# A change to a kernel

A Trainium2 kernel in raw Bass. Each change is traced through the code before it is run; then its result is given, and at the end why.

## The inputs

The reference program's inputs, by name, type and shape:

~~~text
x: float32 [2, 1024, 256]
cond_1024: float32 [2, 256]
L0_cond_weight: float32 [1, 256, 256, 1]
L0_ffn_weight: float32 [256, 256]
L0_ffn_aux_weight1: float32 [256, 256]
L0_ffn_aux_weight2: float32 [256, 256]
L0_ffn_bias: float32 [256]
L1_cond_Wq1: float32 [256, 256]
L1_cond_bq1: float32 [256]
L1_cond_Wq2: float32 [256, 256]
L1_cond_bq2: float32 [256]
L1_cond_Wk1: float32 [256, 256]
L1_cond_bk1: float32 [256]
L1_cond_Wk2: float32 [256, 256]
L1_cond_bk2: float32 [256]
L1_cond_Wv: float32 [512, 256]
L1_cond_bv: float32 [256]
L1_cond_alpha: float32 []
L1_ffn_clip_x: float32 [1]
L1_ffn_clip_down: float32 [1]
L1_ffn_w_gate: float32 [704, 256]
L1_ffn_w_up: float32 [704, 256]
L1_ffn_w_down: float32 [256, 704]
~~~

## The kernel

This version passes the check below. Parts that the changes do not touch are left out, as marked.

~~~python
import math
import struct
from contextlib import ExitStack
import concourse.bass as bass
from concourse import mybir
P = 128
B, L, D, I = 2, 1024, 256, 704
DC = D // P
NQ = L // D
TOK = B * L
NT = TOK // P
TPB = L // P
HALF = 512
NH = TOK // HALF
NG = NH
QP = 256
NP = TOK // QP
PPB = L // QP
IF = I // P
IREST = I - IF * P
IC = IF + 1
# ... lines 22 to 33 left out
assert 2 * IREST == P and DC == 2 and B == 2
def misc_schedule():
# ... lines 36 to 40 left out
    order = [after_scores[0], after_scores[1]]
    for g in range(2, NP):
        order.append(("out", g - 2))
        order += [t[g] for t in (after_scores, after_attend) if g in t]
    at_end = [("out", NP - 2), ("tile", 0), ("up", 1), ("tile", 1)]
    return after_scores, after_attend, at_end, order + at_end
def build_block(nc, x, cond, mix_w, l0_w, l0_a1, l0_a2, l0_bias, wq1, bq1, wq2, bq2, wk1, bk1, wk2, bk2,
# ... lines 48 to 50 left out
    def misc_reads(item):
        return sum(i[0] not in ("query",) for i in misc_order[:misc_at[item] + 1])
    units = [(i, tp * L) for tp in range(B) for i in range(IF)] + [(IF, 0)]
    NU = len(units)
# ... lines 55 to 57 left out
    NMAX = NU - 2
    def units_upto(u, on_pool):
        return sum((v in POOL_UNITS) == on_pool for v in range(u + 1))
    def sums(u):
        return 2 * (u + 1)
    pieces = [(0, 0, "dve", "dve"), (0, 1, "act", "act"), (0, 2, "dve", "pool"), (0, 3, "dve", "pool"),
              (0, 4, "act", "act"), (0, IF, "dve", "dve"),
              (1, 0, "dve", "pool"), (1, 1, "act", "act"), (1, 2, "dve", "pool"), (1, 3, "dve", "pool"),
              (1, 4, "act", "act"), (1, IF, "dve", "pool"),
              (2, 0, "dve", "pool"), (2, 1, "act", "act"), (2, 2, "dve", "pool"), (2, 3, "dve", "pool"),
# ... lines 68 to 78 stand in the diff
        return sum(low_half_on(i, j) == engine for i in range(g + 1) for j in range(4) if (i, j) <= (g, k))
    def rounded_upto(piece, engine):
        return sum(q[2] == engine for q in pieces[:pieces.index(piece) + 1])
    def widened_upto(piece, engine):
        return sum(q[3] == engine for q in pieces[:pieces.index(piece) + 1])
    with ExitStack() as ctx:
        def sb(name, shape, dt, scope=ctx):
            return scope.enter_context(nc.sbuf_tensor(name, shape, dt))
        def sem(name):
            return ctx.enter_context(nc.semaphore(name))
        ident = sb("ident", [P, P], F32)
        identb = sb("identb", [P, P], BF16)
        ones = sb("ones", [P, P], F32)
        rows = sb("rows", [16, P], F32)
# ... lines 93 to 104 left out
        downT = sb("downT", [P, IC, D], BF16)
        on_x = sb("on_x", [P, 2 * D + 2], F32)
        on_s = on_x[:, 0:2 * D].rearrange("p (t d) -> p t d", t=2)
        yrows = on_s[0:B * DC, 0, 0:P]
        tcol = sb("tcol", [P, NT], F32)
        amax = sb("amax", [P, NT], F32)
        hmax = sb("hmax", [P, NU], F32)
        wmax = sb("wmax", [P, 14], F32)
        wsc = sb("wsc", [P, 14], F32)
        winv = sb("winv", [P, 14], F32)
        gus = sb("gus", [P, 12], F32)
        spread = sb("spread", [P, P], F32)
# ... lines 117 to 124 stand in the diff
            cth = sb("cth", [P, 2, DC, HALF], F32R, scope)
            ctl = sb("ctl", [P, 2, DC, HALF], F32R, scope)
        outT = sb("outT", [P, DC, TOK], F32)
        with ExitStack() as scope:
            wl = sb("wl", [P, DC, D], F32, scope)
            diag = sb("diag", [P, B, DC, P], F32, scope)
# ... lines 131 to 138 left out
        wfT = x1T[:, NH - 1, :, D:2 * D]
        wa1T = a1
        wqT, wkT = wf, wl
        with ExitStack() as scope:
            wgn = sb("wgn", [P, IC, D], F32, scope)
            wun = sb("wun", [P, IC, D], F32, scope)
            wdn = sb("wdn", [P, DC, I], F32, scope)
            w8g = sb("w8g", [P, IC * D], BF16, scope)
        w8 = [w8g] + [wgn[:, k * IC // 2:(k + 1) * IC // 2, :].bitcast(BF16).rearrange("p a b -> p (a b)")
                      for k in range(2)]
        sb("hold_weights", [P, 2 * IC * D + DC * I + IC * D // 2], F32)
        with ExitStack() as scope:
            xh = sb("xh", [P, B, DC, NQ * D], F32R, scope)
            xl = sb("xl", [P, B, DC, NQ * D], F32R, scope)
            x1h = sb("x1h", [P, B, DC, L], F32R, scope)
            x1l = sb("x1l", [P, B, DC, L], F32R, scope)
            vh = sb("vh", [P, NT, VW], F32R, scope)
            vl = sb("vl", [P, NT, VW], F32R, scope)
            with ExitStack() as inner:
                wTh = sb("wTh", [P, B, DC, D], F32R, inner)
                wTl = sb("wTl", [P, B, DC, D], F32R, inner)
                mh = sb("mh", [P, DC, D], F32R, inner)
                ml = sb("ml", [P, DC, D], F32R, inner)
            with ExitStack() as inner:
                ptl = sb("ptl", [P, 2, TPB, QP], F32R, inner)
        pth = [pth0, xh[:, 1].rearrange("p c n -> p (c n)").rearrange("p (k q) -> p k q", k=TPB)]
        maxima = downT.rearrange("p i d -> p (i d)").bitcast(F32)
        kmax = maxima[:, 0:2 * QP].rearrange("p (h q) -> p h q", h=2)
        qmax = maxima[:, 2 * QP:3 * QP]
        with ExitStack() as scope:
            hid = sb("hid", [P, IF, TOK], F32, scope)
            hidr = sb("hidr", [P, L], F32, scope)
            hq = sb("hq", [P, IF, TOK], BF16, scope)
            hqr = sb("hqr", [P, L], BF16, scope)
            xq = sb("xq", [P, DC, TOK], BF16, scope)
            xi = sb("xi", [P, DC, TOK], I8, scope)
            hi8 = sb("hi8", [P, IF, TOK], I8, scope)
            hir = sb("hir", [P, L], I8, scope)
            sil = sb("sil", [P, 4, L], F32, scope)
            upc = sb("upc", [P, 2, L], F32, scope)
        ps = ctx.enter_context(nc.psum_tensor("ps", [P, 8, HALF], F32))
# ... lines 180 to 192 stand in the diff
        cs = {}
        at = 0
        for name, n in (("ycol", 4), ("y2", 4), ("s2", 4), ("rt", 4), ("r0", 4), ("t0", 4), ("dn", 4), ("ucol", 2), ("wbcol", 2),
                        ("qk0", 8), ("q1", 4), ("prod", 4), ("pz", 4), ("bb", 2), ("bb0", 1), ("za", 2), ("zn", 2), ("ea", 2), ("se", 2),
                        ("re", 2), ("nap", 2), ("coef", 2), ("xs", 8), ("xsum", 4), ("vx", 4), ("vc", 4),
                        ("rcol", 4), ("ew", 2), ("sg", 2), ("sg127", 2), ("mx", 2), ("m2", 2), ("nb", 2), ("ls", 4),
                        ("rl", 2), ("am", 1), ("sx", 1), ("ix", 1), ("hm", 1), ("hs", 1),
                        ("ih", 1), ("dsc", 2), ("junk", 1)):
            cs[name] = (at, n)
            at += n
        assert at <= 160
        def col(name, i=0, n=1):
            a = cs[name][0] + i
            return small[:, a:a + n]
# ... lines 207 to 246 left out
        am_ready, amT_ps = sem("am_ready"), sem("amT_ps")
        scales_ready = sem("scales_ready")
        ix_ready, xi_dve, xi_act = sem("ix_ready"), sem("xi_dve"), sem("xi_act")
        xq_dve, xq_act, xq_pool = sem("xq_dve"), sem("xq_act"), sem("xq_pool")
        gate_ps, up_ps, sil_ready, upc_ready = sem("gate_ps"), sem("up_ps"), sem("sil_ready"), sem("upc_ready")
# ... lines 252 to 264 stand in the diff
            return w.rearrange("(c p) n -> p c n", p=P)
        def x_rows(b, c):
            return x[b].rearrange("(c p q) f -> c p (q f)", p=P, q=NQ)[c]
        def half(n):
            return slice((n % 2) * HALF, (n % 2 + 1) * HALF)
        def hidden(u):
            i, t = units[u]
            return hid[:, i, t:t + L] if i < IF else hidr[:]
        def queries(t, g, k):
            return t[:, 0, k, (g // 2) % 2 * HALF + g % 2 * QP:(g // 2) % 2 * HALF + (g % 2 + 1) * QP]
        def query_group(t, g, c):
            return t[:, 0, c, half(g)]
        def piece_of(full, short, piece):
            n, i = piece[:2]
            s = slice(n * HALF, (n + 1) * HALF)
            return full[:, i, s] if i < IF else short[:, s]
        def x_piece(t, n, c):
            return t[:, c, n * HALF:(n + 1) * HALF]
# ... lines 283 to 287 left out
        def _(sp):
            sp.dma_start(wl[:], mix_w.rearrange("a (c p) n z -> p (a c) (n z)", p=P)).then_inc(ld_mix, 16)
            sp.dma_start(wf[:], square(l0_w)).then_inc(ld_wf, 16)
            sp.dma_start(a1[:], square(l0_a1)).then_inc(ld_a1, 16)
            sp.dma_start(a2[:], square(l0_a2)).then_inc(ld_a2, 16)
            for c in range(DC):
                sp.dma_start(xn[:, 0, c, half(1)], x_rows(0, c)[:, half(1)]).then_inc(ld_x0[1][c], 16)
            for c in range(DC):
                sp.dma_start(xn[:, 1, c, :], x_rows(1, c)).then_inc(ld_x1[c], 16)
            sp.dma_start(wq2s[:], square(wq2)).then_inc(ld_qk, 16)
            sp.dma_start(wk2s[:], square(wk2)).then_inc(ld_qk, 16)
            sp.dma_start(wq1s[:], square(wq1)).then_inc(ld_q1, 16)
            sp.dma_start(wk1s[:], square(wk1)).then_inc(ld_k1, 16)
            sp.wait_ge(yT_raw_ps, 1)
            for row, v in ((bq2_row, bq2), (bk2_row, bk2)):
                sp.dma_start(row, v.rearrange("(a d) -> a d", a=1).broadcast_to([P, D])).then_inc(ld_bias_rows, 16)
            sp.dma_start(wvf[:], wv.rearrange("(c p) n -> p c n", p=P)).then_inc(ld_v, 16)
            sp.wait_ge(g_ps, 1)
            sp.wait_ge(vec_ps, 1)
            sp.wait_ge(uw_ready, 2 * DC)
            for w, wn in ((w_gate, wgn), (w_up, wun)):
                sp.dma_start(wn[:, 0:IF, :], w[0:IF * P, :].rearrange("(c p) n -> p c n", p=P)).then_inc(ld_ffn, 16)
# ... lines 310 to 330 stand in the diff
            act.dma_start(yrows, cond.rearrange("b (c p) -> (b c) p", p=P)).then_inc(ld_y, 16)
            for c in range(DC):
                act.dma_start(xn[:, 0, c, half(0)], x_rows(0, c)[:, half(0)]).then_inc(ld_x0[0][c], 16)
            act.wait_ge(ones_ready, 1)
            act.activation(col("junk"), ones[:, 0:1], ACT.Sqrt)
            def copy(dst, src, ready):
                act.activation(dst, src, ACT.Copy).then_inc(ready, 1)
# ... lines 338 to 342 left out
            def x0_hi(h, cs=range(DC)):
                for c in cs:
                    act.wait_ge(ld_x0[h][c], 16)
                    copy(xh[:, 0, c, half(h)], xn[:, 0, c, half(h)], xh_ready)
            def x1_hi(c):
                act.wait_ge(ld_x1[c], 16)
                copy(xh[:, 1, c, :], xn[:, 1, c, :], xh_ready)
# ... lines 350 to 355 left out
            def mixed_hi(n, cs=range(DC)):
                for c in cs:
                    act.wait_ge(ct_ps, n * DC + c + 1)
                    copy(cth[:, n % 2, c, :], ps[:, c, :], cth_ready)
            def layer0_out(n, between=None):
                for c in range(DC):
                    act.wait_ge(h_ps, n * DC + c + 1)
                    act.activation(x1T[:, n, c, :], ps[:, 2 + c, :], ACT.Tanh,
# ... lines 364 to 366 left out
                for c in range(DC):
                    act.wait_ge(x1T_ready, n * DC + c + 1)
                    copy(x1h[:, n // 2, c, half(n)], x1T[:, n, c, :], x1h_ready)
            row_norms()
            act.wait_ge(wfT_ps, 1)
            copy(wfT, blocks(3), wfT_ready)
# ... lines 373 to 375 left out
            copy(wa1T[:], blocks(2), wa1T_ready)
# ... lines 377 to 379 left out
            copy(mh[:], blocks(3), mh_ready)
# ... lines 381 to 386 left out
            def turned_queries():
                act.wait_ge(qkT_ps, 1)
                copy(wqT[:], blocks(6), wqT_ready)
# ... lines 390 to 392 left out
            copy(gh[:], ps[:, 6, :], gh_ready)
            layer0_out(1)
            act.wait_ge(wv_ready, 2)
            for c in range(DC):
                copy(wvh[:, c, 0:D], wvf[:, DC + c, :], wv_ready)
# ... lines 398 to 402 left out
            for b in range(B):
# ... lines 404 to 410 left out
            def value_hi(v, bank):
                copy(vh[:, v, 0:D], ps[:, bank, 0:D], vh_ready)
            def softmax(g, between={}):
                for k in range(4):
# ... lines 415 to 420 left out
                    copy(pth[g % 2][:, 2 * k:2 * k + 2, :], prob[:, 2 * k:2 * k + 2, :], pth_ready)
                    if k in between:
                        between[k]()
            def out_hi(item):
                act.wait_ge(misc_ps, misc_at[item] + 1)
                kind, n = item
                g, tiles = (n, 2) if kind == "out" else (NP - 1, 1)
                at_token = g * QP + (0 if kind == "out" else n * P)
                src = ps[:, own_bank.get(item, MISC), 0:tiles * D].rearrange("p (t c q) -> p t c q", t=tiles, c=DC)
                dst = outT[:, :, at_token:at_token + tiles * P].rearrange("p c (t q) -> p c t q", t=tiles)
                copy(dst, src.rearrange("p t c q -> p c t q"), misc_used)
            def extra_read(item):
# ... lines 433 to 437 left out
                else:
                    src = ps[:, own_bank.get(item, MISC), :].bitcast(BF16)
                    kind, c = item
                    act.activation((gateT if kind == "gate" else upT)[:, c, :], src[:, 0:I],
# ... lines 442 to 446 left out
            def rank_rows():
                act.wait_ge(rrow_ps, 1)
                copy(flat(rrow), ps[:, MISC, :], rrow_ready)
# ... lines 450 to 465 left out
            copy(x_piece(xq, 0, 1), x_piece(xi, 0, 1), xq_act)
            act.wait_ge(xi_dve, 2)
            copy(x_piece(xq, 1, 0), x_piece(xi, 1, 0), xq_act)
            act.activation(x_piece(xi, 2, 0), x_piece(outT, 2, 0), ACT.Copy, scale=col("ix")).then_inc(xi_act, 1)
            act.wait_ge(scales_ready, 1)
            def silu(u, s=slice(0, L)):
                act.activation(sil[:, u % 4, s], flat(ps[:, 4 * (u % 2):4 * (u % 2) + 2, :])[:, s], ACT.Silu,
                               scale=gus[:, units[u][0]:units[u][0] + 1]).then_inc(sil_ready, 1)
            def up_copy(u):
                m, up_row = units_upto(u, True) - 1, IC + units[u][0]
# ... lines 476 to 480 left out
            for u in range(NU):
                if u == 0:
                    for a in range(2):
                        act.wait_ge(gate_ps, (1, sums(0))[a])
                        silu(0, slice(a * HALF, (a + 1) * HALF))
                    continue
                act.wait_ge(gate_ps, sums(u))
                if u >= 4:
                    act.wait_ge(*multiplied(u - 4))
# ... lines 490 to 520 stand in the diff
            def link(ins):
                steps[0] += 1
                ins.then_inc(dve_step, 1)
                dve.wait_ge(dve_step, steps[0])
            def low(dst, src, hi, ready):
                dve.tensor_tensor(dst, src, hi.bitcast(F32), ALU.subtract).then_inc(ready, 1)
            dve.memset(gateT[:, 0, 0:HALF].bitcast(F32), TWO_BF16_ONES).then_inc(warm_ready, 1)
# ... lines 528 to 537 left out
            dve.tensor_scalar(col("s2", 0, 4), ps[:, 2, 0:4], MIX_SCALE * MIX_SCALE, 1e-8, ALU.mult,
                              ALU.add).then_inc(s2_ready, 1)
# ... lines 540 to 544 left out
            dve.scalar_tensor_tensor(out=col("dn", 0, 4), in0=col("t0", 0, 4), scalar=1.5 * MIX_SCALE,
                                     in1=col("r0", 0, 4), op0=ALU.add, op1=ALU.mult).then_inc(dn_ready, 1)
            dve.wait_ge(dn_ready, 1)
            def row_scales(b):
                for o in range(DC):
                    dve.tensor_scalar(diag[:, b, o, :], ident[:], col("dn", o * B + b), None,
                                      ALU.mult).then_inc(diag_ready, 1)
            row_scales(0)
            for c in range(DC):
                dve.wait_ge(xh_ready, c + 1)
                low(xl[:, 0, c, half(0)], xn[:, 0, c, half(0)], xh[:, 0, c, half(0)], xl_dve)
# ... lines 556 to 571 left out
            def layer0_add(n):
                for c in range(DC):
                    dve.wait_ge(xT_ps, n * DC + c + 1)
                    dve.wait_ge(tanh_ready, n * DC + c + 1)
                    t = x1T[:, n, c, :]
                    dve.scalar_tensor_tensor(out=t, in0=ps[:, 4 + c, :], scalar=1.0, in1=t, op0=ALU.mult,
                                             op1=ALU.add, accum_out=col("xs", n * DC + c)).then_inc(x1T_ready, 1)
# ... lines 579 to 609 left out
            for c in range(DC):
                link(dve.tensor_scalar(col("q1", 2 * c, 2), col("qk0", 2 * c, 2), cols[:, C_BQ1 + c:C_BQ1 + c + 1],
                                       None, ALU.add))
            for c in range(DC):
                link(dve.scalar_tensor_tensor(out=col("prod", 2 * c, 2), in0=col("qk0", 4 + 2 * c, 2),
                                              scalar=cols[:, C_BK1 + c:C_BK1 + c + 1], in1=col("q1", 2 * c, 2),
                                              op0=ALU.add, op1=ALU.mult))
            dve.tensor_tensor(col("pz", 0, 2), col("prod", 0, 2), col("prod", 2, 2), ALU.add).then_inc(vec_ready, 1)
# ... lines 618 to 625 left out
            link(dve.tensor_tensor(col("bb0"), col("bb", 0), col("bb", 1), ALU.add))
            def broadcast_softmax():
                dve.wait_ge(ea_ready, B)
                link(dve.tensor_scalar(col("se", 0, 2), col("ea", 0, 2), float(L), None, ALU.mult))
# ... lines 630 to 633 left out
                link(dve.tensor_scalar(col("coef", 0, 2), col("nap", 0, 2), float(L), 1.0, ALU.mult, ALU.add))
                dve.wait_ge(sige_ready, 1)
                link(dve.tensor_scalar(col("sg", 0, 2), col("ew", 0, 2), 1.0, None, ALU.add))
                link(dve.reciprocal(col("sg", 0, 2), col("sg", 0, 2)))
                link(dve.tensor_scalar(col("sg127", 0, 2), col("sg", 0, 2), 1.0 / QMAX, None, ALU.mult))
            def rank_one_vectors():
                xs = col("xs", 0, 8).rearrange("p (b h c) -> p b h c", b=B, h=2)
                link(dve.tensor_tensor(col("xsum", 0, 4).rearrange("p (b c) -> p b c", b=B), xs[:, :, 0, :],
                                       xs[:, :, 1, :], ALU.add))
                for b in range(B):
                    into = [col(v, 0, 4).rearrange("p (c b) -> p c b", b=B)[:, :, b] for v in ("vx", "vc")]
# ... lines 645 to 648 left out
            def query_lo(g, c, src):
                dve.wait_ge(qh_ready, g * DC + c + 1)
                dve.scalar_tensor_tensor(out=query_group(xl, g, c), in0=src, scalar=col("ucol", c),
                                         in1=query_group(xh, g, c).bitcast(F32), op0=ALU.add,
# ... lines 653 to 675 left out
            def distances(g, between={}):
                dve.wait_ge(top_ps, g + 1)
                link(dve.tensor_copy(qmax, ps[:, MAXB, QP:2 * QP]))
                for k in range(4):
# ... lines 680 to 682 left out
                    dve.tensor_tensor(prob[:, 2 * k:2 * k + 2, :], ps[:, k, :].rearrange("p (k q) -> p k q", k=2),
                                      qmax.unsqueeze(1).broadcast_to([P, 2, QP]), ALU.subtract).then_inc(d_ready, 1)
# ... lines 685 to 692 left out
            def attention_out(g, tiles=(0, 1)):
# ... lines 694 to 700 left out
                for t in tiles:
                    dve.scalar_tensor_tensor(out=on_s[:, t, :], in0=ps[:, o_bank(g, t), 0:D], scalar=col("rl", t),
                                             in1=rrow[:, g // PPB, :], op0=ALU.mult,
                                             op1=ALU.add).then_inc(o_ready, 1)
                dve.wait_ge(o_ready, 2 * g + tiles[-1] + 1)
            def absolute_max(dst, src, axes):
                dve.tensor_reduce(dst, src, axes, ALU.max, apply_absolute_value=True).then_inc(am_ready, 1)
            def out_max(g):
                absolute_max(amax[:, g:g + 1], on_s, mybir.AxisListType.XY)
            def ffn_weight_scales(k, part):
                dve.wait_ge(ld_ffn, 16 * 7)
                wn, at_col, n = ((wgn, 0, IC // 2), (wun, IC, IC // 2), (wdn, 2 * IC, DC // 2))[k]
                s = slice(at_col + part * n, at_col + (part + 1) * n)
                link(dve.tensor_reduce(wmax[:, s], wn[:, part * n:(part + 1) * n, :], X_AXIS, ALU.max,
                                       apply_absolute_value=True))
                link(dve.tensor_scalar(wsc[:, s], wmax[:, s], 1.0 / QMAX, None, ALU.mult))
                dve.reciprocal(winv[:, s], wsc[:, s]).then_inc(winv_ready, 1)
# ... lines 718 to 720 left out
            def rank_one_columns():
                dve.wait_ge(rank_ps, 1)
                for c in range(DC):
                    dve.scalar_tensor_tensor(out=col("rcol", c * B, B), in0=col("coef", 0, 2),
                                             scalar=cols[:, C_BV + c:C_BV + c + 1],
                                             in1=ps[:, MISC, 2 * c:2 * c + 2],
                                             op0=ALU.mult, op1=ALU.add).then_inc(rcol_ready, 1)
            dve.wait_ge(x1T_ready, DC * NH)
# ... lines 729 to 743 left out
            for g in range(1, NP):
# ... lines 745 to 753 left out
                if g <= IC:
# ... lines 755 to 760 left out
            absolute_max(on_x[:, 2 * D + 1:], on_s[:, 0, :], X_AXIS)
# ... lines 762 to 765 left out
            link(dve.tensor_scalar(spread[:], ps[:, AMAX_BANK, 0:P], col("sg127", 0), None, ALU.mult, ALU.max,
# ... lines 767 to 780 left out
            dve.tensor_scalar(gus[:], wsc[:, 0:12], col("sx"), None, ALU.mult).then_inc(scales_ready, 1)
# ... lines 782 to 785 left out
            def multiply(u, s=slice(0, L)):
                i, k = units[u][0], u % 2
                dve.scalar_tensor_tensor(out=hidden(u)[:, s], in0=flat(ps[:, 4 * k + 2:4 * k + 4, :])[:, s],
                                         scalar=gus[:, IC + i:IC + i + 1], in1=sil[:, u % 4, s], op0=ALU.mult,
                                         op1=ALU.mult).then_inc(hid_dve, 1)
            maxima_taken = [0]
            def hidden_max(u, n=1):
# ... lines 793 to 797 left out
                dve.tensor_reduce(hmax[:, m:m + 1], hidden(u) if n == 1 else hid[:, i:i + n, t:t + L],
# ... lines 799 to 804 left out
            for a in range(2):
                dve.wait_ge(sil_ready, a + 1)
                dve.wait_ge(up_ps, (1, sums(0))[a])
                multiply(0, slice(a * HALF, (a + 1) * HALF))
# ... lines 809 to 822 left out
            hidden_max(9)
            dve.wait_ge(hm_ready, NMAX)
            dve.tensor_reduce(col("hm"), hmax[:, 0:NMAX], X_AXIS, ALU.max).then_inc(hm_ready, 1)
            dve.wait_ge(hmT_ps, 1)
            link(dve.tensor_scalar(spread[:], ps[:, HMAX_BANK, 0:P], col("sg127", 1), None, ALU.mult, ALU.max,
# ... lines 828 to 851 stand in the diff
                        dve.tensor_scalar(piece_of(hi8, hir, q), piece_of(hid, hidr, q), col("ih"), None,
                                          ALU.mult).then_inc(rounded["dve"], 1)
                    if q == pieces[0] and n == 0:
                        widen(q)
                for q in pieces[1:]:
                    if q[0] == n and q[3] == "dve":
# ... lines 858 to 876 stand in the diff
            pool.wait_ge(zeroed, 1)
            pool.affine_select(out=ident[:], in_=ident[:], compare_op=ALU.not_equal, fill=1.0, base=0,
                               pattern=[[-1, P]], channel_multiplier=1).then_inc(ident_ready, 1)
            pool.wait_ge(ident_ready, 1)
            pool.tensor_copy(identb[:], ident[:]).then_inc(ident_ready, 1)
# ... lines 882 to 888 left out
            for at_row, v in vectors:
                pool.dma_start(rows[at_row:at_row + v.shape[0], :], v).then_inc(ld_rows, 16)
            for n, s in enumerate((alpha, clip_x, clip_down)):
                pool.dma_start(scal[:, n:n + 1],
                               s.rearrange("(a b) -> a b", a=1).broadcast_to([P, 1])).then_inc(ld_scal, 16)
# ... lines 894 to 898 left out
            def x1_lo(n):
                for c in range(DC):
                    pool.wait_ge(x1h_ready, n * DC + c + 1)
                    pool.tensor_tensor(x1l[:, n // 2, c, half(n)], x1T[:, n, c, :],
                                       x1h[:, n // 2, c, half(n)].bitcast(F32), ALU.subtract).then_inc(x1l_ready, 1)
            for c in range(DC):
                x_lo(0, c, half(1), DC + c + 1)
            for c in range(DC):
                x_lo(1, c, slice(0, L), 2 * DC + c + 1)
            for n in range(NH):
                x1_lo(n)
            def ffn_weight(k, rows, n):
                wn = (wgn, wun, wdn)[k]
                pool.wait_ge(winv_ready, 2 * k + rows[0] // n + 1)
                if k == 1:
                    pool.wait_ge(w8_ready, IC)
                for i in rows:
                    j = k * IC + i
                    w = wn[:, i, :]
                    link(pool.tensor_scalar(w, w, winv[:, j:j + 1], MAGIC, ALU.mult, ALU.add))
                    link(pool.tensor_scalar(w, w, MAGIC + QMAX, MAGIC - QMAX - 1.0, ALU.min, ALU.max))
                    width = D if k < 2 else I
                    pool.tensor_scalar(w8[k][:, i * width:(i + 1) * width], w, -MAGIC, 1.0, ALU.add,
# ... lines 922 to 929 left out
            for g in range(NP):
                prob_lo(g)
                for m in {2: [0], 3: [1], 4: [2], 5: [3], 6: [4, 5]}.get(g, []):
                    k, part = m // 2, m % 2
                    n = (IC if k < 2 else DC) // 2
# ... lines 935 to 941 left out
            x_widen(3, 0, xi_dve, 5)
            x_widen(3, 1, xi_dve, 6)
            for m, u in enumerate(POOL_UNITS):
                pool.wait_ge(sil_ready, u + 2)
                pool.wait_ge(upc_ready, m + 1)
# ... lines 947 to 963 stand in the diff
                for i in range(DC):
                    for o in range(DC):
                        last = pe.transpose(ps[:, bank, i * D + o * P:i * D + (o + 1) * P], w[:, o, i * P:(i + 1) * P],
                                            ident[:])
                return last
# ... lines 969 to 974 left out
            def keep_warm(bank, n):
                for _ in range(n):
                    pe.matmul(ps[:, bank, :], identb[:], gateT[:, 0, 0:HALF], start=True, stop=True)
            def three_passes(dst, operands, before=None):
                passes = [p for ah, al, bh, bl in operands for p in ((ah, bh), (ah, bl), (al, bh))]
                for n, (a, b) in enumerate(passes):
                    if before:
                        before(n)
                    last = pe.matmul(dst, a, b, start=(n == 0), stop=(n == len(passes) - 1))
                return last
            def mix(n, behind=None):
                b, q0 = n // 2, 2 * (n % 2)
# ... lines 987 to 991 left out
                for c in range(DC):
                    if n >= 1:
                        pe.wait_ge(ctl_ready, (n - 1) * DC + c + 1)
                    for k in range(2):
                        f0 = (q0 + k) * D + c * P
# ... lines 997 to 1002 left out
            def x_T(n):
                b, q0 = n // 2, 2 * (n % 2)
                for c in range(DC):
# ... lines 1006 to 1010 left out
                    for k in range(2):
                        for o in range(DC):
                            f0 = (q0 + k) * D + c * P
                            last = pe.transpose(ps[:, 4 + c, k * D + o * P:k * D + (o + 1) * P],
                                                xn[:, b, o, f0:f0 + P], ident[:])
# ... lines 1016 to 1027 left out
            def warm(n):
                for _ in range(n):
                    pe.matmul(ps[:, 0, :], gateT[:, 0, 0:P], gateT[:, 0, 0:HALF], start=True, stop=True)
# ... lines 1031 to 1043 left out
            def query(g, c, bank):
                b = g // 2
                pe.wait_ge(x1l_ready, DC * (g + 1))
                return three_passes(ps[:, bank, :], [(gh[:, k, c * P:(c + 1) * P], gl[:, k, c * P:(c + 1) * P],
                                                      x1h[:, b, k, half(g)], x1l[:, b, k, half(g)])
# ... lines 1049 to 1053 left out
            pe.transpose(ps[:, 3, 0:B * DC], yrows, ident[0:B * DC, 0:B * DC]).then_inc(yT_raw_ps, 1)
# ... lines 1055 to 1059 left out
            for o in range(DC):
                for k in range(DC):
                    last = pe.matmul(ps[:, 2, o * B:(o + 1) * B], wsq[:, k, o * P:(o + 1) * P],
# ... lines 1063 to 1077 left out
            pe.transpose(ps[:, 2, 0:16], rows[:], ident[0:16, 0:16]).then_inc(rowsT_ps, 1)
# ... lines 1079 to 1083 left out
            pe.wait_ge(wTl_ready, B * DC)
# ... lines 1085 to 1101 left out
            pe.wait_ge(ctl_ready, DC * NH)
# ... lines 1103 to 1112 left out
            def scores(g, between={}):
# ... lines 1114 to 1116 left out
                for k in range(TPB):
                    if g == 0 and k == 4:
                        pe.wait_ge(tanh_ready, DC * NH)
# ... lines 1120 to 1158 left out
            def attend_last():
                g, b = NP - 1, B - 1
                def product(t, k, w, v, **ends):
                    return pe.matmul(ps[:, o_bank(g, t), 0:VW], w[:, k, t * P:(t + 1) * P], v[:, b * TPB + k, :],
                                     start=ends.get("start", False), stop=ends.get("stop", False))
# ... lines 1164 to 1189 left out
            def misc_turn(item):
# ... lines 1191 to 1195 left out
                kind, *at_ = [i for i in misc_order[:misc_at[item]] if i not in own_bank][-1]
                if kind == "query":
                    pe.wait_ge(ql_ready, DC * at_[0] + at_[1] + 1)
                else:
                    pe.wait_ge(misc_used, misc_reads((kind, *at_)))
            def out_T(item):
                kind, n = item
                g, tiles = (n, (0, 1)) if kind == "out" else (NP - 1, (n,))
                pe.wait_ge(o_ready, 2 * g + tiles[-1] + 1)
                for m, t in enumerate(tiles):
                    for c in range(DC):
                        at_col = m * D + c * P
                        last = pe.transpose(ps[:, own_bank.get(item, MISC), at_col:at_col + P],
                                            on_s[:, t, c * P:(c + 1) * P], ident[:])
                return last
            def ffn_weight_T(kind, c):
                k = {"gate": 0, "up": 1}[kind]
                pe.wait_ge(w8_ready, (k + 1) * IC)
                dst = ps[:, own_bank.get((kind, c), MISC), :].bitcast(BF16)
                for i in range(IC):
                    m = P if i < IF else IREST
                    last = pe.transpose(dst[:, i * P:i * P + m], w8[k][0:m, i * D + c * P:i * D + (c + 1) * P],
                                        identb[0:m, 0:m])
                return last
            def down_weight_T(c):
                pe.wait_ge(w8_ready, 2 * IC + DC)
                dst = ps[:, down_bank[c], :].bitcast(BF16)
                for i in range(IF):
                    pe.transpose(dst[:, i * P:(i + 1) * P], w8[2][:, c * I + i * P:c * I + (i + 1) * P], identb[:])
                pe.transpose(dst[:, IF * P:IC * P], w8[2][:, (c + 1) * I - P:(c + 1) * I], identb[:])
                pe.transpose(dst[0:IREST, IF * P:IC * P], w8[2][:, (c + 1) * I - IREST:(c + 1) * I],
# ... lines 1227 to 1241 left out
            def rank_rows():
                pe.wait_ge(ql_ready, DC + 1)
                pe.wait_ge(rcol_ready, DC)
                for b in range(B):
                    for c in range(DC):
                        last = pe.transpose(ps[:, MISC, b * D + c * P:b * D + (c + 1) * P],
                                            col("rcol", c * B + b).broadcast_to([P, P]), ident[:])
                last.then_inc(rrow_ps, 1)
            def values(vs):
                for v in vs:
# ... lines 1252 to 1254 left out
                    if v == 2:
                        pe.wait_ge(x1T_ready, DC * NH)
# ... lines 1257 to 1261 left out
            def rank_column(m):
                if m == 0:
                    pe.wait_ge(vxc_ready, 2 * B)
                    pe.wait_ge(vl_ready, 2)
                for k in range(DC):
                    for n, (w, v) in enumerate(((wvf[:, DC + k, :], "vx"), (wvf[:, k, :], "vc"))):
                        last = pe.matmul(ps[:, MISC, 2 * m:2 * m + 2], w[:, m * P:(m + 1) * P], col(v, k * B, B),
# ... lines 1269 to 1292 left out
            def ffn_half(u, g, a):
                i, t0 = units[u]
                k = u % 2
                for side in range(1 if i < IF else 2):
                    lo, m = (0, P) if i < IF else (side * IREST, IREST)
                    t = t0 + side * L + a * HALF
                    h = t // HALF
# ... lines 1300 to 1304 left out
                    for c in range(DC):
                        last = pe.matmul(ps[lo:lo + m, 4 * k + 2 * g + a, :], (gateT, upT)[g][:, c, i * P:i * P + m],
                                         xq[:, c, t:t + HALF], start=(c == 0), stop=(c == DC - 1))
                return last.then_inc(up_ps if g else gate_ps, 1)
            def up_read(u):
                return (upc_ready, units_upto(u, True)) if u in POOL_UNITS else multiplied(u)
            def spread_max(column, bank):
                return pe.transpose(ps[:, bank, 0:P], column.broadcast_to([P, P]), ident[:])
            pe.wait_ge(am_ready, NP + 2)
            spread_max(col("am"), AMAX_BANK).then_inc(amT_ps, 1)
            keep_warm(0, 7)
# ... lines 1316 to 1326 left out
            gate(2)
            for u in range(2, NU):
                if u + 1 < NU:
                    gate(u + 1)
                pe.wait_ge(*up_read(u - 2))
# ... lines 1332 to 1428 stand in the diff
          "L1_ffn_clip_down", "L1_ffn_w_gate", "L1_ffn_w_up", "L1_ffn_w_down"]
def kernel(**inputs):
    import numpy as np
    import concourse.bacc as bacc
    from concourse.bass_utils import run_bass_kernel_spmd
    nc = bacc.Bacc("TRN2", target_bir_lowering=False, num_devices=1)
    arrays, args = {}, []
    for name in INPUTS:
        a = np.ascontiguousarray(inputs[name])
        if a.ndim == 0:
# ... lines 1439 to 1445 stand in the diff
~~~

## The check

Each version is built for the chip and then run in the instruction-level simulator with its race detector on. The run must end, and the outputs must be finite and agree with the reference within bounds. A version can fail by a data race, a semaphore race, a deadlock, NaN or inf, wrong values, a read of memory that it has not written, or a refusal by the build. The simulator fills memory that was never written with NaN and refuses most reads of bytes that still belong to an earlier tile.

## Change 1, to the kernel above

~~~diff
--- before.py
+++ after.py
@@ -68,11 +68,6 @@
               (2, 4, "act", "act"),
               (3, 0, "dve", "pool"), (3, 1, "act", "act"), (3, 2, "dve", "pool"), (3, 3, "dve", "pool"),
               (3, 4, "act", "act")]
-    ROWS = 2
-    def add_on(n, oc):
-        return "dve" if (n, oc) == (NH - 1, DC - 1) else "pool"
-    def added_upto(n, oc):
-        return sum(add_on(i, j) == add_on(n, oc) for i in range(ROWS, n + 1) for j in range(DC) if (i, j) <= (n, oc))
     def low_half_on(g, k):
         return "dve" if g == NP - 1 and k > 0 else "pool"
     def low_halves(g, k, engine):
@@ -117,8 +112,6 @@
         x1T = sb("x1T", [P, NH, DC, HALF], F32)
         with ExitStack() as scope:
             xn = sb("xn", [P, B, DC, NQ * D], F32, scope)
-        with ExitStack() as scope:
-            yst = sb("yst", [P, NH, DC, HALF], F32, scope)
         prob = sb("prob", [P, TPB, QP], F32)
         pth0 = sb("pth0", [P, TPB, QP], F32R)
         with ExitStack() as scope:
@@ -180,13 +173,13 @@
         MISC, MAXB = 7, 6
         own_bank = {("out", NP - 2): 2, ("tile", 0): 3, ("tile", 1): MAXB, ("up", 1): 4}
         down_bank = (5, 4)
-        last_bank = (3, 4)
         def o_bank(g, t):
             return t if g == NP - 1 else 4 + t
         def value_bank(v):
             return (6, 7, 4, 5)[v] if v < 4 else (5, 7, 4)[v % 3]
-        AMAX_BANK, HMAX_BANK, WSC_BANK, WARM_BANK = 1, 5, 6, 7
-        wbc = on_s
+        def out_bank(n, c, s):
+            return 0 if (n, c, s.start) == (NH - 1, DC - 1, D) else DC * n + c
+        AMAX_BANK, HMAX_BANK, WARM_BANK = 1, 5, 7
         rrow = wvf[:, 0:B, :]
         bq2_row, bk2_row = on_s[:, 0, :], on_s[:, 1, :]
         junk_row = spread[:].bitcast(BF16)
@@ -252,13 +245,9 @@
         hid_dve, hid_pool = sem("hid_dve"), sem("hid_pool")
         hm_ready, hmT_ps, ih_ready = sem("hm_ready"), sem("hmT_ps"), sem("ih_ready")
         downT_ps, downT_ready = sem("downT_ps"), sem("downT_ready")
-        x1b_ps, x1n_ready, wbc_ps, wbc_ready = sem("x1b_ps"), sem("x1n_ready"), sem("wbc_ps"), sem("wbc_ready")
-        rows_ps, scaled_ready, last_scaled = sem("rows_ps"), sem("scaled_ready"), sem("last_scaled")
-        added = {e: sem(f"added_{e}") for e in ("dve", "pool")}
         rounded = {e: sem(f"rounded_{e}") for e in ("dve", "act")}
         hq_ready = {e: sem(f"hq_ready_{e}") for e in ("dve", "act", "pool")}
-        yT_ps, yT_ready, y_ps, y_ready, stored = (sem("yT_ps"), sem("yT_ready"), sem("y_ps"), sem("y_ready"),
-                                                  sem("stored"))
+        yT_ps, yT_ready, stored = sem("yT_ps"), sem("yT_ready"), sem("stored")
         def blocks(bank):
             return ps[:, bank, :].rearrange("p (c n) -> p c n", c=DC)
         def square(w):
@@ -310,21 +299,17 @@
                 for side in range(2):
                     sp.dma_start(wn[side * IREST:(side + 1) * IREST, IF, :], w[IF * P:I, :]).then_inc(ld_ffn, 16)
             sp.dma_start(wdn[:], w_down.rearrange("(c p) n -> p c n", p=P)).then_inc(ld_ffn, 16)
-            for n in range(NH):
-                b, q0 = n // 2, 2 * (n % 2)
-                rows_of = out[b].rearrange("(c p q) f -> c p (q f)", p=P, q=NQ)
-                for oc in range(DC):
-                    if (n, oc) == (NH - 1, DC - 1):
-                        break
-                    if n < ROWS:
-                        sp.wait_ge(y_ready, n * DC + oc + 1)
-                    else:
-                        sp.wait_ge(added["pool"], added_upto(n, oc))
-                    sp.dma_start(rows_of[oc][:, q0 * D:(q0 + 2) * D], yst[:, n, oc, :]).then_inc(stored, 16)
+            for n in range(NH - 1):
+                for c in range(DC):
+                    sp.wait_ge(yT_ready, n * DC + c + 1)
+                    sp.dma_start(out[n, c], x1T[:, n, c, :]).then_inc(stored, 16)
+            n = NH - 1
+            sp.wait_ge(yT_ready, n * DC + 1)
+            sp.dma_start(out[n, 0], x1T[:, n, 0, :]).then_inc(stored, 16)
             for k in range(2):
-                sp.wait_ge(added["dve"], k + 1)
-                sp.dma_start(rows_of[DC - 1][:, (q0 + k) * D:(q0 + k + 1) * D],
-                             yst[:, NH - 1, DC - 1, k * D:(k + 1) * D]).then_inc(stored, 16)
+                s = slice(k * D, (k + 1) * D)
+                sp.wait_ge(yT_ready, n * DC + 2 + k)
+                sp.dma_start(out[n, 1, :, s], x1T[:, n, 1, s]).then_inc(stored, 16)
             sp.wait_ge(stored, 16 * (NH * DC + 1))
         @block.scalar
         def _(act):
@@ -490,31 +475,18 @@
                 silu(u)
                 if u - AHEAD in POOL_UNITS:
                     up_copy(u - AHEAD)
-            def rows_out(n, ocs=range(DC)):
-                for oc in ocs:
-                    act.wait_ge(y_ps, n * DC + oc + 1)
-                    copy(yst[:, n, oc, :], ps[:, 4 + 2 * (n % 2) + oc, :], y_ready)
-            for m in range((NH - ROWS) * DC):
-                act.wait_ge(x1b_ps, m + 1)
-                copy(yst[:, ROWS + m // DC, m % DC, :], ps[:, (0, 1, 4)[m % 3], :], x1n_ready)
-            act.wait_ge(wbc_ps, 1)
-            for k in range(2):
-                copy(wbc[:, k, :], ps[:, WSC_BANK, 0:D], wbc_ready)
             for c in range(DC):
                 act.wait_ge(downT_ps, c + 1)
                 copy(downT[:, :, c * P:(c + 1) * P],
                      ps[:, down_bank[c], :].bitcast(BF16)[:, 0:IC * P].rearrange("p (i n) -> p i n", i=IC), downT_ready)
             act.wait_ge(ih_ready, 1)
             for q in pieces:
-                if q[:2] == (NH - 1, 0):
-                    rows_out(0)
                 if q[2] == "act":
                     act.activation(piece_of(hi8, hir, q), piece_of(hid, hidr, q), ACT.Copy,
                                    scale=col("ih")).then_inc(rounded["act"], 1)
                 if q[3] == "act":
                     act.wait_ge(rounded[q[2]], rounded_upto(q, q[2]))
                     copy(piece_of(hq, hqr, q), piece_of(hi8, hir, q), hq_ready["act"])
-            rows_out(1)
         @block.vector
         def _(dve):
             steps = [0]
@@ -828,24 +800,13 @@
                                    accum_out=col("hs")))
             dve.reciprocal(col("ih"), col("hs")).then_inc(ih_ready, 1)
             dve.wait_ge(ih_ready, 1)
-            def down_out(n):
-                for c in range(DC):
-                    dve.wait_ge(yT_ps, n * DC + c + 1)
-                    t = x1T[:, n, c, :]
-                    dve.scalar_tensor_tensor(out=t, in0=ps[:, 2 * (n % 2) + c, :], scalar=col("dsc", c), in1=t,
-                                             op0=ALU.mult, op1=ALU.add).then_inc(yT_ready, 1)
-            def scaled(n, ocs=range(DC)):
-                for oc in ocs:
-                    dve.wait_ge(rows_ps, (n - ROWS) * DC + oc + 1)
-                    dve.scalar_tensor_tensor(out=x1T[:, n, oc, :].rearrange("p (k d) -> p k d", k=2),
-                                             in0=ps[:, 2 * (n % 2) + oc, :].rearrange("p (k d) -> p k d", k=2),
-                                             scalar=col("hs"), in1=wbc[:], op0=ALU.mult,
-                                             op1=ALU.mult).then_inc(scaled_ready, 1)
+            def down_out(n, c, s=slice(0, HALF)):
+                t = x1T[:, n, c, s]
+                dve.scalar_tensor_tensor(out=t, in0=ps[:, out_bank(n, c, s), s], scalar=col("dsc", c), in1=t,
+                                         op0=ALU.mult, op1=ALU.add).then_inc(yT_ready, 1)
             def widen(q):
                 dve.wait_ge(rounded[q[2]], rounded_upto(q, q[2]))
                 dve.tensor_copy(piece_of(hq, hqr, q), piece_of(hi8, hir, q)).then_inc(hq_ready["dve"], 1)
-            dve.wait_ge(wbc_ready, 2)
-            dve.wait_ge(x1n_ready, (NH - ROWS) * DC)
             for n in range(NH):
                 for q in pieces:
                     if q[0] == n and q[2] == "dve":
@@ -858,19 +819,18 @@
                         widen(q)
                 if n == 0:
                     link(dve.tensor_scalar(col("dsc", 0, 2), wsc[:, 12:14], col("hs"), None, ALU.mult))
-                if n >= 1:
-                    (down_out if n - 1 < ROWS else scaled)(n - 1)
-            def scaled_last(oc, k):
-                n, s = NH - 1, slice(k * D, (k + 1) * D)
-                dve.wait_ge(rows_ps, (NH - 1 - ROWS) * DC + 1 + k + 1)
-                at_bank = ps[:, last_bank[k], 0:D]
-                dve.scalar_tensor_tensor(out=at_bank, in0=at_bank, scalar=col("hs"), in1=wbc[:, k, :], op0=ALU.mult,
-                                         op1=ALU.mult).then_inc(last_scaled, 1)
-                dve.wait_ge(last_scaled, k + 1)
-                dve.tensor_tensor(yst[:, n, oc, s], at_bank, yst[:, n, oc, s], ALU.add).then_inc(added["dve"], 1)
-            scaled(NH - 1, [0])
+                if n >= 2:
+                    for c in range(DC):
+                        dve.wait_ge(yT_ps, DC * (n - 2) + c + 1)
+                        down_out(n - 2, c)
+            for c in range(DC):
+                dve.wait_ge(yT_ps, DC * (NH - 2) + c + 1)
+                down_out(NH - 2, c)
+            dve.wait_ge(yT_ps, DC * (NH - 1) + 1)
+            down_out(NH - 1, 0)
             for k in range(2):
-                scaled_last(DC - 1, k)
+                dve.wait_ge(yT_ps, DC * (NH - 1) + 2 + k)
+                down_out(NH - 1, 1, slice(k * D, (k + 1) * D))
         @block.gpsimd
         def _(pool):
             pool.memset(ident[:], 0.0).then_inc(zeroed, 1)
@@ -947,17 +907,10 @@
                 pool.tensor_tensor(hidden(u), upc[:, m % 2, :], sil[:, u % 4, :], ALU.mult).then_inc(hid_pool, 1)
             pool.wait_ge(hid_pool, len(POOL_UNITS))
             pool.wait_ge(ih_ready, 1)
-            pool.wait_ge(x1n_ready, (NH - ROWS) * DC)
             for q in pieces:
                 if q[3] == "pool":
                     pool.wait_ge(rounded[q[2]], rounded_upto(q, q[2]))
                     pool.tensor_copy(piece_of(hq, hqr, q), piece_of(hi8, hir, q)).then_inc(hq_ready["pool"], 1)
-            for n in range(ROWS, NH):
-                for oc in range(DC):
-                    if add_on(n, oc) == "pool":
-                        pool.wait_ge(scaled_ready, (n - ROWS) * DC + oc + 1)
-                        pool.tensor_tensor(yst[:, n, oc, :], x1T[:, n, oc, :], yst[:, n, oc, :],
-                                           ALU.add).then_inc(added["pool"], 1)
         @block.tensor
         def _(pe):
             def square_T(bank, w):
@@ -1332,97 +1285,48 @@
                 for a in range(2):
                     ffn_half(u, 1, a)
             pe.wait_ge(sil_ready, NU + 1)
-            for m in range((NH - ROWS) * DC):
-                n, oc = ROWS + m // DC, m % DC
-                if m >= 3:
-                    pe.wait_ge(x1n_ready, m - 2)
-                for k in range(2):
-                    for c in range(DC):
-                        s = k * D + oc * P
-                        last = pe.transpose(ps[:, (0, 1, 4)[m % 3], k * D + c * P:k * D + (c + 1) * P],
-                                            x1T[:, n, c, s:s + P], ident[:])
-                last.then_inc(x1b_ps, 1)
             pe.wait_ge(upc_ready, len(POOL_UNITS))
-            for c in range(DC):
-                last = pe.transpose(ps[:, WSC_BANK, c * P:(c + 1) * P],
-                                    wsc[:, 12 + c:13 + c].broadcast_to([P, P]), ident[:])
-            last.then_inc(wbc_ps, 1)
+            keep_warm(WARM_BANK, 4)
             down_weight_T(0)
-            pe.wait_ge(x1n_ready, 3)
             down_weight_T(1)
-            keep_warm(WARM_BANK, 5)
+            keep_warm(WARM_BANK, 10)
             pe.wait_ge(downT_ready, 1)
             pe.wait_ge(hm_ready, NMAX + 1)
             spread_max(col("hm"), HMAX_BANK).then_inc(hmT_ps, 1)
             keep_warm(WARM_BANK, 5)
             def down(n):
                 b = n // 2
-                if n == 0:
-                    pe.wait_ge(x1n_ready, (NH - ROWS) * DC)
-                    pe.wait_ge(downT_ready, DC)
-                    pe.wait_ge(*up_read(NU - 1))
-                def product(i, c):
-                    dst = ps[:, 2 * (n % 2) + c, :]
+                side = slice(b * IREST, (b + 1) * IREST)
+                def product(i, c, start, stop, s=slice(0, HALF)):
+                    dst, w = ps[:, out_bank(n, c, s), s], slice(c * P, (c + 1) * P)
                     if i < IF:
-                        return pe.matmul(dst, downT[:, i, c * P:(c + 1) * P], hq[:, i, n * HALF:(n + 1) * HALF],
-                                         start=(i == 0), stop=False)
-                    side = slice(b * IREST, (b + 1) * IREST)
-                    return pe.matmul(dst, downT[side, IF, c * P:(c + 1) * P], hqr[side, half(n)], start=False,
-                                     stop=True).then_inc(yT_ps, 1)
+                        t = n * HALF
+                        return pe.matmul(dst, downT[:, i, w], hq[:, i, t + s.start:t + s.stop], start=start, stop=stop)
+                    t = n % 2 * HALF
+                    return pe.matmul(dst, downT[side, IF, w], hqr[side, t + s.start:t + s.stop], start=start,
+                                     stop=stop)
                 def piece_ready(i):
                     q = [q for q in pieces if q[:2] == (n, i)]
                     if q:
                         pe.wait_ge(hq_ready[q[0][3]], widened_upto(q[0], q[0][3]))
-                def row_product(i, oc, k, start, stop, dst):
-                    at = k * D + oc * P
-                    if i < IF:
-                        t = n * HALF + at
-                        return pe.matmul(dst, hq[:, i, t:t + P], downT[:, i, :], start=start, stop=stop)
-                    side, t = slice(b * IREST, (b + 1) * IREST), n % 2 * HALF + at
-                    return pe.matmul(dst, hqr[side, t:t + P], downT[side, IF, :], start=False, stop=stop)
-                def rows(i, oc):
+                order = list(range(IC)) if n < 2 else [IF] + list(range(IF))
+                last_block = n == NH - 1
+                for i in order:
+                    piece_ready(i)
+                    for c in range(1 if last_block else DC):
+                        last = product(i, c, i == order[0], i == order[-1])
+                        if i == order[-1]:
+                            last.then_inc(yT_ps, 1)
+                if last_block:
+                    pe.wait_ge(yT_ready, 1)
                     for k in range(2):
-                        last = row_product(i, oc, k, i == 0 and k == 0, i == IF and k == 1,
-                                           ps[:, 2 * (n % 2) + oc, k * D:(k + 1) * D])
-                    if i == IF:
-                        last.then_inc(rows_ps, 1)
-                if n == NH - 1:
-                    for oc in range(DC):
-                        pe.wait_ge(yT_ready, (n - 2) * DC + oc + 1)
-                        if oc == 0:
-                            for i in range(IC):
-                                piece_ready(i)
-                                rows(i, oc)
-                            continue
-                        pe.wait_ge(y_ready, DC)
-                        for k in range(2):
-                            for i in range(IC):
-                                last = row_product(i, oc, k, i == 0, i == IF, ps[:, last_bank[k], 0:D])
-                            last.then_inc(rows_ps, 1)
-                    return
-                for i in range(IC):
-                    piece_ready(i)
-                    for c in range(DC):
-                        if i == 0 and n >= 2:
-                            pe.wait_ge(yT_ready, (n - 2) * DC + c + 1)
-                        (product if n < ROWS else rows)(i, c)
-            def rows_back(n):
-                pe.wait_ge(yT_ready, DC * (n + 1))
-                if n == 1:
-                    pe.wait_ge(wbc_ready, 2)
-                for oc in range(DC):
-                    for k in range(2):
-                        for c in range(DC):
-                            s = k * D + oc * P
-                            last = pe.transpose(ps[:, 4 + 2 * (n % 2) + oc, k * D + c * P:k * D + (c + 1) * P],
-                                                x1T[:, n, c, s:s + P], ident[:])
-                    last.then_inc(y_ps, 1)
-            down(0)
-            down(1)
-            rows_back(0)
-            down(2)
-            rows_back(1)
-            down(3)
+                        for i in order:
+                            last = product(i, 1, i == order[0], i == order[-1], slice(k * D, (k + 1) * D))
+                        last.then_inc(yT_ps, 1)
+            pe.wait_ge(downT_ready, DC)
+            pe.wait_ge(*up_read(NU - 1))
+            for n in range(NH):
+                down(n)
 INPUTS = ["x", "cond_1024", "L0_cond_weight", "L0_ffn_weight", "L0_ffn_aux_weight1", "L0_ffn_aux_weight2",
           "L0_ffn_bias", "L1_cond_Wq1", "L1_cond_bq1", "L1_cond_Wq2", "L1_cond_bq2", "L1_cond_Wk1", "L1_cond_bk1",
           "L1_cond_Wk2", "L1_cond_bk2", "L1_cond_Wv", "L1_cond_bv", "L1_cond_alpha", "L1_ffn_clip_x",
@@ -1439,7 +1343,8 @@
             a = a.reshape(1)
         arrays[f"in_{name}"] = a
         args.append(nc.dram_tensor(f"in_{name}", a.shape, mybir.dt.from_np(a.dtype), kind="ExternalInput").ap())
-    args.append(nc.dram_tensor("result", (B, L, D), F32, kind="ExternalOutput").ap())
+    args.append(nc.dram_tensor("result", (NH, DC, P, HALF), F32, kind="ExternalOutput").ap())
     build_block(nc, *args)
     r = run_bass_kernel_spmd(nc, [arrays], core_ids=[0])
-    return r.results[0]["result"]
+    y = r.results[0]["result"].reshape(B, 2, DC, P, 2, D)
+    return np.ascontiguousarray(y.transpose(0, 5, 1, 4, 2, 3)).reshape(B, L, D)
~~~

### Trace

1. Hunks in order.
 - `ROWS`, `add_on`, `added_upto` go, and so does the `yst` scope in SBUF.
 - `last_bank`, `WSC_BANK` and `wbc` go. `out_bank(n, c, s)` is new.
 - Semaphores for the row path go. `yT_ps`, `yT_ready` and `stored` stay.
 - SP stores `x1T` pieces into `out[n, c]`.
 - ACT loses `rows_out`, the `x1n` copies and the `wbc` copies.
 - DVE loses `scaled` and `scaled_last`. `down_out` takes one (n, c, s).
 - Pool loses its wait on `x1n_ready` and its adds.
 - PE loses the `x1b` and `wsc` transposes and `rows_back`. `down` now makes only transposed products, and the warm counts change.
 - The result becomes (4, 2, 128, 512), rearranged on the host.

2. Does removing `yst` shift later tensors? Its scope opened after the `xn` scope closed and closed before `prob`. Both are 16 KiB per partition (`xn` 2·2·1024·4, `yst` 4·2·512·4), so `yst` only reused released space. `prob` starts where it did.

3. Banks from `out_bank`: n=0 uses 0 and 1, n=1 uses 2 and 3, n=2 uses 4 and 5, n=3 c=0 uses 6. For n=3 c=1 the start-0 half uses 7 and the start-256 half uses 0, columns 256:512. Producer and consumer call the same function with equal `s`, so they agree. No output exceeds 512 fp32.

4. Who held those banks before? NU = 2·5+1 = 11. Unit 10 uses banks 0-3, unit 9 uses 4-7. `pe.wait_ge(sil_ready, NU + 1)` asks for 12, which is two increments of unit 0 plus ten others, so every gate bank has been read. Up banks 2 and 3 of unit 10 are covered by `pe.wait_ge(*up_read(NU - 1))`, still ahead of `down(0)`.

5. Up banks 6 and 7 of unit 9: does `keep_warm(WARM_BANK, 4)` on bank 7 come too early? It follows `pe.wait_ge(upc_ready, len(POOL_UNITS))`. The definition of `POOL_UNITS` is left out, so that unit 9 belongs to it is not printed. The version before wrote bank 6 (`WSC_BANK`) straight after that same wait, so the edge needed there is the one needed here; the change neither weakens nor moves it.

6. Bank 4 lost `pe.wait_ge(x1n_ready, 3)` before `down_weight_T(1)`. That wait guarded the `x1b` transposes in banks 0, 1 and 4, which are gone. The last earlier use of bank 4 is gate 9, covered in step 4. Bank 5 holds `down_weight_T(0)`; `spread_max` into `HMAX_BANK` 5 waits `downT_ready` 1, the ACT read's completion.

7. Can `down(2)` c=1 write bank 5 while DVE still reads the spread maximum? `down(0)` first calls `piece_ready(0)`, which waits on `hq_ready["dve"]`. That widening follows `dve.wait_ge(ih_ready, 1)`, which follows the DVE read of bank 5. Bank 4 in `down(2)` follows `pe.wait_ge(downT_ready, DC)`. Bank 7 in `down(3)` had only PE's own warm writes since unit 9, and matmuls complete in program order.

8. Reuse of bank 0 by the last half: `pe.wait_ge(yT_ready, 1)`. DVE's first increment is `down_out(0, 0)`, the sole reader of bank 0, attached to that instruction. The new `start=True` clears only bits of data already consumed. DVE is then reading other banks, so no collision on bank 0.

9. Accumulation and operands. For n=0 the order is 0..5, starting at i=0 and stopping at 5. For n≥2 it is 5, 0..4: the K=64 product starts and writes all 128 output partitions, then the full-height products add. Both operands of the K=64 product sit on `side`, partitions 64:128 for b=1. Each c has its own bank, so no two open groups share a zero region.

10. Input waits when IF comes first: n=2 and n=3 have no printed (n, IF) piece, so nothing is waited. They read `hqr` columns 0:512 and 512:1024, made by pieces (0, IF) and (1, IF), which PE waited on in `down(0)` and `down(1)`. The split half of n=3 rereads pieces already waited for in its c=0 loop.

11. Counts. `yT_ps`: 6 from n=0..2, then 7, 8, 9. DVE waits 1..6, then `DC * 3 + 1` = 7, then 8 and 9. `yT_ready` rises in the same sequence; SP waits 1..6, 7, 8, 9. Stores are 6+1+2 = 9, matching `16 * (NH * DC + 1)`. The shared `stored` is waited on only at its full total.

12. Deadlock? DVE first blocks on `yT_ps` in its n=2 trip, after rounding n=0, 1 and 2. `down(0)` needs pieces of n=0: DVE's are done, ACT no longer stops between pieces, and Pool follows the list. At n=3 DVE waits 3 and 4 after rounding n=3. PE's wait for `yT_ready` 1 comes at `down(3)`, met by DVE's n=2 trip. No cycle.

13. Removed waits on `x1n_ready` and `wbc_ready` in DVE and Pool: did they guard `hq` or `hi8`? They protected `yst` and `wbc`. The writes to `hq` still follow `ih_ready`, which rests on every hidden maximum and therefore every silu.

14. Residual values: `x1T` for n≥2 was formerly overwritten by `scaled`; now it is read in place as the residual, in the same [feature, token] layout as the product. `dsc` is linked in trip n=0, before its first use in trip n=2. The DMA of `x1T[:, 3, 1, 0:256]` overlaps DVE writing only columns 256:512.

15. Host layout. `x_T` puts x[b, o·512 + p·4 + 2h + k, c·128 + f] at `x1T[f, n, c, k·256 + o·128 + p]`. The reshape gives axes (b, h, c, f, k, o·128+p); `transpose(0, 5, 1, 4, 2, 3)` gives (b, op, h, k, c, f), so row = op·4 + 2h + k. It matches.

16. No fault was found. The riskiest new access is the second use of bank 0 by the final half tile, closed by `pe.wait_ge(yT_ready, 1)`; next is bank 5 after the maximum, closed through `ih_ready` and `hq_ready`. The remaining doubt is in lines left out. The version is expected to pass.

Verdict before the run: it passes the check (chance of passing: 91 in 100).

### Result

The version passed the check. It also gave the right result on a Trainium2 chip.

## Why change 1 passed

A near version failed with a data race:

~~~text
PsumBankConflict: PSUM bank conflict (core 0): DVE READ(ps) and the earlier PE WRITE(ps) both use PSUM bank 7, partitions 0-31, and nothing orders them: the earlier instruction is PE instruction #1440 and engine DVE is only synchronized with PE instructions through #1434.
Prior Instruction I-3173 :  PE Matmult out=[dt.float32@ps_set+3840:[[4096, 128], [1, 256]]] in=[dt.bfloat16@hq_set+9984:[[10240, 128], [1, 256]], dt.bfloat16@downT_set+1152:[[1536, 128], [1, 128]]] start_tensor_calc=False stop_tensor_calc=True tile_size=(128, 128) tile_position=(0, 0)  update:S[yT_ps]++1
[cut]
~~~

From that version to this one:

~~~diff
--- before.py
+++ after.py
@@ -178,4 +178,6 @@
         def value_bank(v):
             return (6, 7, 4, 5)[v] if v < 4 else (5, 7, 4)[v % 3]
+        def out_bank(n, c, s):
+            return 0 if (n, c, s.start) == (NH - 1, DC - 1, D) else DC * n + c
         AMAX_BANK, HMAX_BANK, WARM_BANK = 1, 5, 7
         rrow = wvf[:, 0:B, :]
@@ -801,5 +803,5 @@
             def down_out(n, c, s=slice(0, HALF)):
                 t = x1T[:, n, c, s]
-                dve.scalar_tensor_tensor(out=t, in0=ps[:, DC * n + c, s], scalar=col("dsc", c), in1=t,
+                dve.scalar_tensor_tensor(out=t, in0=ps[:, out_bank(n, c, s), s], scalar=col("dsc", c), in1=t,
                                          op0=ALU.mult, op1=ALU.add).then_inc(yT_ready, 1)
             def widen(q):
@@ -1297,5 +1299,5 @@
                 side = slice(b * IREST, (b + 1) * IREST)
                 def product(i, c, start, stop, s=slice(0, HALF)):
-                    dst, w = ps[:, DC * n + c, s], slice(c * P, (c + 1) * P)
+                    dst, w = ps[:, out_bank(n, c, s), s], slice(c * P, (c + 1) * P)
                     if i < IF:
                         t = n * HALF
@@ -1317,4 +1319,5 @@
                             last.then_inc(yT_ps, 1)
                 if last_block:
+                    pe.wait_ge(yT_ready, 1)
                     for k in range(2):
                         for i in order:
~~~

The place most easily broken is the last block's `c=1` output, made in two halves. DVE reads the first half as soon as `yT_ps` reaches 8, while PE goes straight on to the second. `out_bank` keeps the halves in different banks: columns 0:256 in bank 7, columns 256:512 in bank 0.

The near version used `DC * n + c`, bank 7 for both. Its message names the PE write at `ps_set+3840`, which is 7·512+256. The operands `hq_set+9984` (4·2048+1792) and `downT_set+1152` (4·256+128) make it product `i=4` of the second half. DVE was synchronized through #1434; six products later comes #1440. The DVE operand is cut off, so its read is likely the first half's `down_out`. Disjoint columns do not help: the Trainium skill's PSUM page says two engines on one bank and quadrant collide whatever the address.

Moving the half to bank 0 creates a new reuse, since `down_out(0, 0)` reads that bank. `pe.wait_ge(yT_ready, 1)` closes it, because DVE's first `yT_ready` increment is attached to that read. Writer and reader share `out_bank`, so they agree on the bank.

The trace in hindsight. Step 8 decided half of it: bank 0's reuse is ordered by `yT_ready`. Step 3 listed banks 7 and 0 but never asked why the halves are apart, so the overlap of DVE's read with PE's next half went unexamined.

Step 12, "ACT no longer stops between pieces": ACT still runs `act.wait_ge(rounded[q[2]], ...)`, though only on its own increments. Step 13, "They protected `yst` and `wbc`": DVE's `x1n_ready` wait also kept `scaled` from overwriting `x1T` before PE's transposes had read it.

Step 14, "`x1T` for n≥2 was formerly overwritten by `scaled`", is too broad: `scaled(NH - 1, [0])` left `x1T[:, 3, 1, :]` alone, and `scaled_last` wrote PSUM and `yst` instead.

Step 5 leaned on the unprinted `POOL_UNITS`, and step 13's chain to every silu runs through left-out lines; the passing run raised no fault there.

To carry over. When an output tile is split so that one engine reads the first part while PE makes the second, check that the parts lie in different PSUM banks, and that the borrowed bank's last reader is waited for.
